# A change to a kernel

A Trainium2 kernel in raw Bass. Each change is traced through the code before it is run; then its result is given, and at the end why.

## The inputs

From the reference program:

~~~python
kernel_name = 'mk_adj_resnorm_d1_adj_r2_8797a3'
_drawn_inputs = setup_inputs
def setup_inputs(seed: int=0):
    np.random.seed(seed)
    _w = jnp.asarray
    def _rec_inputs():
        import jax
        import jax.numpy as jnp
        _gk = jax.random.key(seed)
        x = -0.0002928 + 1 * jax.random.normal(jax.random.fold_in(_gk, 1), (8, 1024, 128), jnp.float32)
        _w = (1.0 + jnp.arange(1024, dtype=jnp.float32)) ** (-0.5)
        _w = _w / _w.mean()
        _pij = jnp.clip(0.0078125 * _w[:, None] * _w[None, :], 0.0, 1.0)
        _a = jax.random.uniform(jax.random.fold_in(_gk, 2), (8, 1024, 1024)) < _pij
        _af = _a.astype(jnp.float32)
        adj = _af
        _nm = jnp.ones((8, 1024), dtype=bool)
        nodemask = jnp.where(_nm, 1.0, 0.0).astype(jnp.float32)
        return (x, adj, nodemask)
    x, adj, nodemask = _rec_inputs()
    def _L0_gnn_setup():
        import jax, jax.numpy as jnp
        import numpy as np
        B, N, C, L = (32, 512, 128, 4)
        def _gru_cell(m, h, w_ih, w_hh, b_ih, b_hh):
            gx = m @ w_ih.T + b_ih
            gh = h @ w_hh.T + b_hh
            xr, xz, xn = jnp.split(gx, 3, axis=-1)
            hr, hz, hn = jnp.split(gh, 3, axis=-1)
            r = jax.nn.sigmoid(xr + hr)
            z = jax.nn.sigmoid(xz + hz)
            n = jnp.tanh(xn + r * hn)
            return (1.0 - z) * n + z * h
        key = jax.random.key(seed)
        ks = jax.random.split(key, 8)
        x = jax.random.normal(ks[0], (B, N, C), dtype=jnp.float32)
        adj = jax.random.randint(ks[1], (B, N, N), 0, 2).astype(jnp.float32)
        mask = jnp.ones((B, N), dtype=jnp.float32)
        s = 1.0 / np.sqrt(C)
        weight = jax.random.uniform(ks[2], (L, C, C), minval=-s, maxval=s, dtype=jnp.float32)
        w_ih = jax.random.uniform(ks[3], (L, 3 * C, C), minval=-s, maxval=s, dtype=jnp.float32)
        w_hh = jax.random.uniform(ks[4], (L, 3 * C, C), minval=-s, maxval=s, dtype=jnp.float32)
        b_ih = jax.random.uniform(ks[5], (L, 3 * C), minval=-s, maxval=s, dtype=jnp.float32)
        b_hh = jax.random.uniform(ks[6], (L, 3 * C), minval=-s, maxval=s, dtype=jnp.float32)
        return {'x': x, 'adj': adj, 'mask': mask, 'weight': weight, 'w_ih': w_ih, 'w_hh': w_hh, 'b_ih': b_ih, 'b_hh': b_hh}
    _L0_gnn_all = _L0_gnn_setup()
    _L0_gnn_in = {k: v for k, v in _L0_gnn_all.items() if k in ('weight', 'w_ih', 'w_hh', 'b_ih', 'b_hh')}
    del _L0_gnn_all
    return {'x': x, 'adj': adj, 'nodemask': nodemask, 'L0_gnn_weight': _L0_gnn_in['weight'], 'L0_gnn_w_ih': _L0_gnn_in['w_ih'], 'L0_gnn_w_hh': _L0_gnn_in['w_hh'], 'L0_gnn_b_ih': _L0_gnn_in['b_ih'], 'L0_gnn_b_hh': _L0_gnn_in['b_hh']}
def setup_inputs(seed=0):
    import zlib
    import numpy as np
    out = dict(_drawn_inputs(seed))
    spreads = {}
    factors = {}
    for name, (base, spread) in spreads.items():
        noise = np.random.default_rng([zlib.crc32(name.encode()), seed]).standard_normal(out[name].shape)
        drawn = base * np.exp(spread * noise) if base else spread * noise
        out[name] = jnp.asarray(drawn.astype(out[name].dtype))
    for name, factor in factors.items():
        out[name] = (out[name] * factor).astype(out[name].dtype)
    return out
~~~

## The kernel

This version passes the check below. Parts that the changes do not touch are left out, as marked.

~~~python
from contextlib import ExitStack
import concourse.bass as bass
from concourse import mybir
F32 = mybir.dt.float32
F32R = mybir.dt.float32r
I32 = mybir.dt.int32
ALU = mybir.AluOpType
ACT = mybir.ActivationFunctionType
AX = mybir.AxisListType
P = 128
EPS = 1e-5
def gnn_kernel(nc, x, adj, nodemask, weight, w_ih, w_hh, b_ih, b_hh, out):
    B, N, C = x.shape
    L = weight.shape[0]
    NB = N // P
    H = N // 2
    HB = NB // 2
    G = 3
    PAIRS = B // 2
    STEPS = 2 * L
    HS = 2 * STEPS
    HS_IN = HS - 4
    LOWBITS = 0xFFF
    ctx = ExitStack()
    with ctx:
        def sb(name, shape, dt=F32):
            return ctx.enter_context(nc.sbuf_tensor(name, shape, dt))
        def sem(name):
            return ctx.enter_context(nc.semaphore(name))
        adj_hi = sb("adj_hi", [P, 2, NB, N], F32R)
# ... lines 31 to 33 left out
        nat_hi = sb("nat_hi", [P, 2, NB, C], F32R)
        nat_lo = sb("nat_lo", [P, 2, NB, C], F32R)
        hT = sb("hT", [P, 2, N])
# ... lines 37 to 40 left out
        work = sb("work", [P, 4, 2, H])
        r_sb, z_sb, t_sb, n_sb = (work[:, i] for i in range(4))
        wx_hi = sb("wx_hi", [P, L, G * C], F32R)
        wx_lo = sb("wx_lo", [P, L, G * C], F32R)
        wh_hi = sb("wh_hi", [P, L, G * C], F32R)
        wh_lo = sb("wh_lo", [P, L, G * C], F32R)
        ident = sb("ident", [P, P])
        ones = sb("ones", [P, P])
        rows = sb("rows", [P, 2, P])
        bias = sb("bias", [P, 2, L * G])
        bsum = sb("bsum", [P, L * G])
        mask = sb("mask", [P, B * NB])
        low = sb("low", [P, N], I32)
        lowf = sb("lowf", [P, 1])
        flag = sb("flag", [P, 1], I32)
# ... lines 56 to 60 left out
        p_S = [ctx.enter_context(nc.psum_tensor(f"p_S{h}", [P, H], F32)) for h in range(2)]
        p_r = ctx.enter_context(nc.psum_tensor("p_r", [P, H], F32))
        p_z = ctx.enter_context(nc.psum_tensor("p_z", [P, H], F32))
        p_hn = ctx.enter_context(nc.psum_tensor("p_hn", [P, H], F32))
        p_xn = ctx.enter_context(nc.psum_tensor("p_xn", [P, H], F32))
        p_tr = [ctx.enter_context(nc.psum_tensor(f"p_tr{h}", [P, HB, P], F32)) for h in range(2)]
        p_start = [[p_S[0], p_S[1], p_r, p_z], [p_hn, p_xn, p_tr[0], p_tr[1]]]
        def flat(t):
            return t[:, :] if len(t.shape) == 2 else t[:, :, :].rearrange("p a b -> p (a b)")
        w_nat = work[:, 0].rearrange("p a b -> p (a b)")[:, 0:L * C].rearrange("p (l d) -> p l d", l=L)
        wih_nat = work[:, 1:3].rearrange("p a b c -> p (a b c)")[:, 0:L * G * C].rearrange("p (q d) -> p q d", q=L * G)
        whh_nat = hT[:, :, :].rearrange("p a b -> p (a b)")[:, 0:L * G * C].rearrange("p (q d) -> p q d", q=L * G)
        wT = y[:, 0].rearrange("p a b -> p (a b)")[:, 0:L * C]
        wihT = y[:, 1].rearrange("p a b -> p (a b)")[:, 0:2 * G * C]
        ident_zero = sem("ident_zero")
        ident_made = sem("ident_made")
        rows_in = sem("rows_in")
        w_in = sem("w_in")
        start_tr = sem("start_tr")
        start_copied = sem("start_copied")
        start_joined = sem("start_joined")
        start_hi = sem("start_hi")
        start_lo = sem("start_lo")
        rows_tr = sem("rows_tr")
        rows_out = sem("rows_out")
        adj_loaded = [sem(f"adj_loaded{j}") for j in range(NB)]
        adj_ready = sem("adj_ready")
        adj_checked = sem("adj_checked")
        low_zero = sem("low_zero")
        x_loaded = [sem(f"x_loaded{s}") for s in range(2)]
        y_loaded = [sem(f"y_loaded{s}") for s in range(2)]
        out_stored = [sem(f"out_stored{s}") for s in range(2)]
        xnat_hi = sem("xnat_hi")
        xnat_lo = sem("xnat_lo")
# ... lines 95 to 97 left out
        s_done = sem("s_done")
# ... lines 99 to 104 left out
        r_act = sem("r_act")
# ... lines 106 to 122 left out
        y_normed = sem("y_normed")
        low_masked = sem("low_masked")
        low_red = sem("low_red")
        low_sum = sem("low_sum")
        flag_made = sem("flag_made")
# ... lines 128 to 144 left out
        CHAIN = 5
# ... lines 146 to 148 left out
        out_v = out.rearrange("b (j p) c -> b p j c", p=P)
        def pairs(eng, body):
            body(0, True, False)
            with eng.Fori(1, PAIRS - 1) as p:
                body(p, False, False)
            body(PAIRS - 1, False, True)
        def general(eng, body, stores=False):
            eng.wait_ge(flag_made, 1)
            with eng.If(eng.value_load(flag[0:1, 0:1], min_val=0, max_val=1) != 0):
                with eng.Fori(0, B) as b:
                    body(b)
                if stores:
                    eng.wait_ge(out_stored[1], 16 * (PAIRS + B))
        def half(h):
            return slice(h * H, (h + 1) * H)
        block = ctx.enter_context(nc.Block())
        @block.sync
        def _(sp):
            sp.dma_start(w_nat, weight.rearrange("l p d -> p l d")).then_inc(w_in, 16)
            sp.dma_start(wih_nat, w_ih.rearrange("l (q p) d -> p (l q) d", p=P)).then_inc(w_in, 16)
            sp.dma_start(whh_nat, w_hh.rearrange("l (q p) d -> p (l q) d", p=P)).then_inc(w_in, 16)
            sp.dma_start(rows[0:L * G, 0, :], b_ih.rearrange("l (q p) -> (l q) p", p=P)).then_inc(rows_in, 16)
            sp.dma_start(rows[L * G:2 * L * G, 0, :], b_hh.rearrange("l (q p) -> (l q) p", p=P)).then_inc(rows_in, 16)
            sp.dma_start(rows[0:B * NB, 1, :], nodemask.rearrange("b (j p) -> (b j) p", p=P)).then_inc(rows_in, 16)
            sp.dma_start(x_in[:, 0], x_v[0]).then_inc(x_loaded[0], 16)
            for j in range(NB):
                sp.dma_start(adj_in[:, j], adj_v[0, j]).then_inc(adj_loaded[j], 16)
            sp.dma_start(x_in[:, 1], x_v[1]).then_inc(x_loaded[1], 16)
            for j in range(NB):
                sp.wait_ge(adj_ready, j + 1)
                sp.wait_ge(adj_checked, j + 1)
                sp.dma_start(adj_in[:, j], adj_v[1, j]).then_inc(adj_loaded[j], 16)
            def next_adj(p, s):
                for j in range(NB):
                    sp.wait_ge(adj_checked, NB * (2 * p + 1 + s) + j + 1)
                    sp.wait_ge(adj_ready, NB * (2 * p + 1 + s) + j + 1)
                    sp.dma_start(adj_in[:, j], adj_v[2 * p + 2 + s, j]).then_inc(adj_loaded[j], 16)
            def store(p, s):
                sp.wait_ge(y_normed, 2 * p + s + 1)
                sp.dma_start(out_v[2 * p + s], y[:, s]).then_inc(out_stored[s], 16)
            def body(p, first, last):
                if first:
                    sp.wait_ge(start_joined, L)
                else:
                    store(p - 1, 1)
                for s in range(2):
                    if not first:
                        sp.wait_ge(out_stored[s], 16 * p)
                    sp.dma_start(y[:, s], x_v[2 * p + s]).then_inc(y_loaded[s], 16)
                if not last:
                    next_adj(p, 0)
                    for s in range(2):
                        sp.wait_ge(x_tr, 4 * p + 2 * s + 2)
                        sp.wait_ge(xnat_lo, 2 * p + s + 1)
                        sp.dma_start(x_in[:, s], x_v[2 * p + 2 + s]).then_inc(x_loaded[s], 16)
                    next_adj(p, 1)
                store(p, 0)
            pairs(sp, body)
            store(PAIRS - 1, 1)
            for s in range(2):
                sp.wait_ge(out_stored[s], 16 * PAIRS)
            def graph(b):
                sp.dma_start(adj_in[:, :, :], adj_v[b].rearrange("j p n -> p j n")).then_inc(g_loaded, 16)
                sp.dma_start(x_in[:, 0], x_v[b]).then_inc(g_loaded, 16)
                sp.wait_ge(out_stored[1], 16 * PAIRS + 16 * b)
                sp.dma_start(y[:, 0], x_v[b]).then_inc(g_loaded, 16)
                sp.wait_ge(g_normed, b + 1)
                sp.dma_start(out_v[b], y[:, 0]).then_inc(out_stored[1], 16)
            general(sp, graph, stores=True)
        @block.tensor
        def _(pe):
            pe.wait_ge(ident_made, 1)
            pe.wait_ge(w_in, 48)
            for l in range(L):
                pw, pi, ph, pj = p_start[l % 2]
                if l >= 2:
                    pe.wait_ge(start_lo, l - 1)
                nc.tensor.transpose(flat(pw)[:, 0:C], w_nat[:, l], ident[:, :])
                for q in range(G):
                    nc.tensor.transpose(flat(pi)[:, q * C:(q + 1) * C], wih_nat[:, G * l + q], ident[:, :])
                for q in range(G):
                    last = nc.tensor.transpose(flat(ph)[:, q * C:(q + 1) * C], whh_nat[:, G * l + q], ident[:, :])
                last.then_inc(start_tr, 1)
                pe.wait_ge(start_copied, l + 1)
                nc.tensor.matmul(flat(pj)[:, 0:G * C], wT[:, l * C:(l + 1) * C],
                                 wihT[:, (l % 2) * G * C:(l % 2 + 1) * G * C],
                                 start=True, stop=True).then_inc(start_joined, 1)
            pe.wait_ge(start_lo, L)
            pe.wait_ge(rows_in, 48)
            nc.tensor.transpose(p_r[:, 0:2 * L * G], rows[0:2 * L * G, 0, :], ident[0:2 * L * G, 0:2 * L * G])
            nc.tensor.transpose(p_z[:, 0:B * NB], rows[0:B * NB, 1, :], ident[0:B * NB, 0:B * NB]).then_inc(rows_tr, 1)
            pe.wait_ge(rows_out, 2)
            def transpose_x(p, s, first):
                pe.wait_ge(x_loaded[s], 16 * (p + 1))
                for h in range(2):
                    if not first:
                        pe.wait_ge(y_added, 4 * (p - 1) + 2 * s + h + 1)
                    elif s == 1:
                        pe.wait_ge(xT_done, h + 1)
                    for i in range(HB):
                        last = nc.tensor.transpose(p_tr[h][:, i, :], x_in[:, s, h * HB + i], ident[:, :])
                    last.then_inc(x_tr, 1)
            def transpose_h(p, g, h):
                pe.wait_ge(h_new, HS * p + 2 * g + h + 1)
                if g == STEPS - 1:
                    pass
                for i in range(HB):
                    n0 = h * H + i * P
                    last = nc.tensor.transpose(p_tr[h][:, i, :], hT[:, g % 2, n0:n0 + P], ident[:, :])
                last.then_inc(h_tr, 1)
            def aggregate(p, g):
                l, s = divmod(g, 2)
                if l == 0:
                    pe.wait_ge(xnat_lo, 2 * p + s + 1)
                else:
                    pe.wait_ge(nat_split, HS_IN * p + 2 * (g - 2) + 2)
                for h in range(2):
                    for j in range(NB):
                        if l == 0 and h == 0:
                            pe.wait_ge(adj_ready, NB * (2 * p + s) + j + 1)
                        for part in (nat_hi, nat_lo):
                            last = nc.tensor.matmul(p_S[h][:, :], part[:, s, j], adj_hi[:, s, j, half(h)],
                                                    start=(j == 0 and part is nat_hi),
                                                    stop=(j == NB - 1 and part is nat_lo))
                    last.then_inc(s_done, 1)
            def product(bank, w, l, q, v, start, stop):
                w_h, w_l = w
                v_h, v_l = v
                cols = slice(q * C, (q + 1) * C)
                nc.tensor.matmul(bank[:, :], w_h[:, l, cols], v_h, start=start, stop=False)
                nc.tensor.matmul(bank[:, :], w_h[:, l, cols], v_l, start=False, stop=False)
                return nc.tensor.matmul(bank[:, :], w_l[:, l, cols], v_h, start=False, stop=stop)
            def gates(p, g, h, first):
# ... lines 282 to 304 left out
                product(p_z, (wx_hi, wx_lo), l, 1, fed, False, True).then_inc(z_done, 1)
            def transpose_former(p, g, h, first):
                if g == 0:
                    if not first:
                        pe.wait_ge(xT_done, 4 * p + h + 1)
                        transpose_h(p - 1, STEPS - 1, h)
                else:
                    if g == 1:
                        pe.wait_ge(xT_done, 4 * p + 2 + h + 1)
                    else:
                        pe.wait_ge(nat_split, HS_IN * p + 2 * (g - 2) + h + 1)
                    transpose_h(p, g - 1, h)
            def body(p, first, last):
                for g in range(STEPS):
                    if g < 2:
                        transpose_x(p, g, first)
                    aggregate(p, g)
                    for h in range(2):
                        transpose_former(p, g, h, first)
                        gates(p, g, h, first)
            pairs(pe, body)
            for h in range(2):
                pe.wait_ge(y_added, 4 * (PAIRS - 1) + h + 1)
                transpose_h(PAIRS - 1, STEPS - 1, h)
            pe.wait_ge(low_red, 1)
            nc.tensor.matmul(p_r[:, 0:1], ones[:, :], lowf[:, 0:1], start=True, stop=True).then_inc(low_sum, 1)
            def graph(b):
                pe.wait_ge(g_loaded, 48 * b + 48)
                for h in range(2):
                    for i in range(HB):
                        last = nc.tensor.transpose(p_tr[h][:, i, :], x_in[:, 0, h * HB + i], ident[:, :])
                    last.then_inc(g_xtr, 1)
                for l in range(L):
                    if l:
                        pe.wait_ge(g_nat, (L - 1) * b + l)
                    for h in range(2):
                        for j in range(NB):
                            last = nc.tensor.matmul(p_S[h][:, :], x_in[:, 0, j], adj_in[:, j, half(h)],
                                                    start=(j == 0), stop=(j == NB - 1))
                        last.then_inc(g_s, 1)
                    for h in range(2):
                        m = 2 * L * b + 2 * l + h
                        if l == 0:
                            pe.wait_ge(g_xT, 2 * b + h + 1)
                        if l or h:
                            pe.wait_ge(g_dve, CHAIN * m)
                        pe.wait_ge(g_s_out, m + 1)
                        for bank, q, fed, state in ((p_r, 0, True, True), (p_z, 1, True, True),
                                                    (p_hn, 2, False, True), (p_xn, 2, True, False)):
                            terms = []
                            if fed:
                                terms += [(w, g_S[:, half(h)]) for w in (wx_hi, wx_lo)]
                            if state:
                                terms += [(w, hT[:, 0, half(h)]) for w in (wh_hi, wh_lo)]
                            for n, (w, v) in enumerate(terms):
                                last = nc.tensor.matmul(bank[:, :], w[:, l, q * C:(q + 1) * C].bitcast(F32), v,
                                                        start=(n == 0), stop=(n == len(terms) - 1))
                        last.then_inc(g_gates, 1)
                    pe.wait_ge(g_dve, CHAIN * (2 * L * b + 2 * l + 2))
                    for j in range(NB):
                        last = nc.tensor.transpose(p_tr[j // HB][:, j % HB, :], hT[:, 0, j * P:(j + 1) * P], ident[:, :])
                    last.then_inc(g_tr, 1)
            general(pe, graph)
        @block.scalar
        def _(act):
            def copy(dst, src):
                return nc.scalar.activation(dst, src, ACT.Copy)
            for l in range(L):
                pw, pi, ph, pj = p_start[l % 2]
                act.wait_ge(start_tr, l + 1)
                copy(wh_hi[:, l], flat(ph)[:, 0:G * C])
                act.wait_ge(start_joined, l + 1)
                copy(wx_hi[:, l], flat(pj)[:, 0:G * C]).then_inc(start_hi, 1)
            def take_adj(p, s, j):
                act.wait_ge(adj_loaded[j], 16 * (2 * p + s + 1))
                copy(adj_hi[:, s, j], adj_in[:, j]).then_inc(adj_ready, 1)
            def split_x(p, s, first):
                act.wait_ge(x_loaded[s], 16 * (p + 1))
                if not first:
                    act.wait_ge(s_done, HS * (p - 1) + 2 * (STEPS - 2 + s) + 2)
                copy(nat_hi[:, s], x_in[:, s]).then_inc(xnat_hi, 1)
            def take_xT(p, s):
                for h in range(2):
                    act.wait_ge(x_tr, 4 * p + 2 * s + h + 1)
                    copy(hT[:, s, half(h)], flat(p_tr[h]))
                    copy(hT_hi[:, s, half(h)], flat(p_tr[h])).then_inc(xT_hi, 1)
            def take_former(p, g, h):
                act.wait_ge(h_tr, HS * p + 2 * g + h + 1)
                copy(nat_hi[:, g % 2, h * HB:(h + 1) * HB], p_tr[h][:, :, :]).then_inc(nat_hi_made, 1)
            def gate(dst, bank, done, made, func, b, p, k):
                act.wait_ge(done, HS * p + k + 1)
                nc.scalar.activation(dst, bank, func, bias=b).then_inc(made, 1)
            def s_high(p, g, h):
                act.wait_ge(s_done, HS * p + 2 * g + h + 1)
                copy(S_hi[:, h], p_S[h][:, :]).then_inc(s_hi_made, 1)
            def h_high(p, g, h):
                act.wait_ge(h_new, HS * p + 2 * g + h + 1)
                copy(hT_hi[:, g % 2, half(h)], hT[:, g % 2, half(h)]).then_inc(h_hi_made, 1)
            def body(p, first, last):
                for g in range(STEPS):
                    l, s = divmod(g, 2)
                    blocks = {0: ((p, 1), ((), (3, 4), (5, 6), (7,))),
                              STEPS - 2: ((p + 1, 0), ((), (0,), (1,), (2, 3, 4))),
                              STEPS - 1: ((p + 1, 0), ((5,), (6,), (7,), ()))}
                    graph_of, places = blocks.get(g, (None, ((),) * 4))
                    if last and g:
                        places = ((),) * 4
                    def fill(n):
                        for j in places[n]:
                            take_adj(*graph_of, j)
                    if l == 0:
                        take_xT(p, s)
                    s_high(p, g, 0)
                    if 1 <= g <= STEPS - 2:
                        h_high(p, g - 1, 1)
                    if g == 0:
                        split_x(p, 1, first)
                    elif g == STEPS - 1 and not last:
                        split_x(p + 1, 0, False)
                    fill(0)
                    s_high(p, g, 1)
                    if 1 <= g <= STEPS - 2:
                        take_former(p, g - 1, 0)
                    fill(1)
                    for h in range(2):
                        k = 2 * g + h
                        gate(r_sb[:, h], p_r[:, :], r_done, r_act, ACT.Sigmoid, bsum[:, G * l:G * l + 1], p, k)
                        gate(z_sb[:, h], p_z[:, :], z_done, z_act, ACT.Sigmoid, bsum[:, G * l + 1:G * l + 2], p, k)
                        if h == 0 and 1 <= g <= STEPS - 2:
                            take_former(p, g - 1, 1)
                        gate(n_sb[:, h], t_sb[:, h], t_add, n_act, ACT.Tanh, bias[:, 0, G * l + 2:G * l + 3], p, k)
                        if h == 0:
                            fill(2)
                    if l < L - 1:
                        h_high(p, g, 0)
                    fill(3)
                    if g == STEPS - 1 and not last:
                        for j in range(3):
                            take_adj(p + 1, 1, j)
            split_x(0, 0, True)
            for j in range(NB):
                take_adj(0, 0, j)
            for j in range(3):
                take_adj(0, 1, j)
            act.wait_ge(rows_out, 2)
            pairs(act, body)
            def graph(b):
                for h in range(2):
                    act.wait_ge(g_xtr, 2 * b + h + 1)
                    copy(hT[:, 0, half(h)], flat(p_tr[h])).then_inc(g_xT, 1)
                for l in range(L):
                    for h in range(2):
                        act.wait_ge(g_s, 2 * L * b + 2 * l + h + 1)
                        copy(g_S[:, half(h)], p_S[h][:, :]).then_inc(g_s_out, 1)
                    for h in range(2):
                        m = 2 * L * b + 2 * l + h
                        act.wait_ge(g_gates, m + 1)
                        nc.scalar.activation(r_sb[:, 0], p_r[:, :], ACT.Sigmoid, bias=bsum[:, G * l:G * l + 1])
                        nc.scalar.activation(z_sb[:, 0], p_z[:, :], ACT.Sigmoid,
                                             bias=bsum[:, G * l + 1:G * l + 2]).then_inc(g_rz, 1)
                        act.wait_ge(g_dve, CHAIN * m + 2)
                        nc.scalar.activation(n_sb[:, 0], t_sb[:, 0], ACT.Tanh,
                                             bias=bias[:, 0, G * l + 2:G * l + 3]).then_inc(g_n, 1)
            general(act, graph)
        @block.vector
        def _(dve):
            def lo(dst, src, hi):
                return nc.vector.tensor_tensor(dst, src, hi.bitcast(F32), ALU.subtract)
            nc.vector.memset(ones[:, :], 1.0)
            nc.vector.memset(low[:, :], 0).then_inc(low_zero, 1)
            dve.wait_ge(low_zero, 1)
            for l in range(L):
                pw, pi, ph, pj = p_start[l % 2]
                dve.wait_ge(start_tr, l + 1)
                if l >= 2:
                    dve.wait_ge(start_joined, l - 1)
                nc.vector.tensor_copy(wT[:, l * C:(l + 1) * C], flat(pw)[:, 0:C])
                nc.vector.tensor_copy(wihT[:, (l % 2) * G * C:(l % 2 + 1) * G * C],
                                      flat(pi)[:, 0:G * C]).then_inc(start_copied, 1)
                dve.wait_ge(start_hi, l + 1)
                lo(wh_lo[:, l], flat(ph)[:, 0:G * C], wh_hi[:, l])
                lo(wx_lo[:, l], flat(pj)[:, 0:G * C], wx_hi[:, l]).then_inc(start_lo, 1)
            dve.wait_ge(rows_tr, 1)
            nc.vector.tensor_copy(bias[:, :, :].rearrange("p a b -> p (a b)"), p_r[:, 0:2 * L * G]).then_inc(rows_out, 1)
            nc.vector.tensor_copy(mask[:, :], p_z[:, 0:B * NB])
            dve.wait_ge(rows_out, 1)
            nc.vector.tensor_tensor(bsum[:, :], bias[:, 0], bias[:, 1], ALU.add).then_inc(rows_out, 1)
            def check_adj(p, s, j, first=False):
                dve.wait_ge(adj_loaded[j], 16 * (2 * p + s + 1))
                if not (first and s == 0 and j == 0):
                    dve.wait_ge(adj_checked, NB * (2 * p + s) + j)
                nc.vector.tensor_tensor(low[:, :], low[:, :], adj_in[:, j].bitcast(I32),
                                        ALU.bitwise_or).then_inc(adj_checked, 1)
            def split_x(p, s):
                dve.wait_ge(xnat_hi, 2 * p + s + 1)
                lo(nat_lo[:, s], x_in[:, s], nat_hi[:, s]).then_inc(xnat_lo, 1)
            def take_xT(p, s):
                for h in range(2):
                    dve.wait_ge(xT_hi, 4 * p + 2 * s + h + 1)
                    lo(hT_lo[:, s, half(h)], flat(p_tr[h]), hT_hi[:, s, half(h)]).then_inc(xT_done, 1)
            def take_former(p, g, h):
                dve.wait_ge(nat_hi_made, HS_IN * p + 2 * g + h + 1)
                lo(nat_lo[:, g % 2, h * HB:(h + 1) * HB], p_tr[h][:, :, :],
                   nat_hi[:, g % 2, h * HB:(h + 1) * HB]).then_inc(nat_split, 1)
# ... lines 509 to 523 left out
            def wait_stats(p, s, h):
                dve.wait_ge(y_stats, 4 * p + 2 * s + h + 1)
            def moments(s, h):
                for j in range(h * HB, (h + 1) * HB):
                    last = nc.vector.bn_aggr(mv[:, s, j], stats[:, j])
                if h == 1:
                    last.then_inc(y_aggr, 1)
            def variance_eps(p, s):
                dve.wait_ge(y_aggr, 2 * p + s + 1)
                nc.vector.tensor_scalar(vare[:, s], mv[:, s, :, 1], EPS, None, ALU.add).then_inc(var_eps, 1)
            def normalise(p, s):
                dve.wait_ge(rstd_made, 2 * p + s + 1)
                for j in range(NB):
                    last = nc.vector.tensor_scalar(y[:, s, j], y[:, s, j], mv[:, s, j, 0:1], rstd[:, s, j:j + 1],
                                                   ALU.subtract, ALU.mult)
                last.then_inc(y_normed, 1)
            def s_low(p, g, h):
                dve.wait_ge(s_hi_made, HS * p + 2 * g + h + 1)
                lo(S_lo[:, h], p_S[h][:, :], S_hi[:, h]).then_inc(s_split, 1)
            def new_state(p, g, h):
                dve.wait_ge(d_mul, HS * p + 2 * g + h + 1)
                nc.vector.tensor_tensor(hT[:, g % 2, half(h)], n_sb[:, h], t_sb[:, h], ALU.add).then_inc(h_new, 1)
            def h_low(p, g, h):
                dve.wait_ge(h_hi_made, HS_IN * p + 2 * g + h + 1)
                lo(hT_lo[:, g % 2, half(h)], hT[:, g % 2, half(h)], hT_hi[:, g % 2, half(h)]).then_inc(h_split, 1)
            def body(p, first, last):
                checks = [(p, 1, j) for j in range(NB)] + [(p + 1, 0, j) for j in range(NB) if not last]
                def fill(g):
                    if g and checks:
                        check_adj(*checks.pop(0))
                for g in range(STEPS):
# ... lines 555 to 557 left out
                        new_state(p, g - 1, 1)
                    elif not first:
                        new_state(p - 1, STEPS - 1, 1)
                    if l == 0:
                        take_xT(p, s)
                    s_low(p, g, 0)
                    if 1 <= g <= STEPS - 2:
                        h_low(p, g - 1, 1)
                    if g == 0:
                        split_x(p, 1)
# ... lines 568 to 571 left out
                    for h in range(2):
# ... lines 573 to 586 left out
                        dve.wait_ge(t_mul, HS * p + k + 1)
                        nc.vector.tensor_tensor(t_sb[:, h], p_xn[:, :], t_sb[:, h], ALU.add).then_inc(t_add, 1)
                        if h == 0:
                            if ended:
# ... lines 591 to 598 left out
                    if l < L - 1:
                        h_low(p, g, 0)
                    fill(g)
                    if g == 0 and not first:
                        normalise(p - 1, 1)
                    elif g == STEPS - 1:
                        normalise(p, 0)
            split_x(0, 0)
            for j in range(NB):
                check_adj(0, 0, j, True)
            pairs(dve, body)
            new_state(PAIRS - 1, STEPS - 1, 1)
            for h in range(2):
                residual(PAIRS - 1, 1, h)
                wait_stats(PAIRS - 1, 1, h)
                moments(1, h)
            variance_eps(PAIRS - 1, 1)
            normalise(PAIRS - 1, 1)
            dve.wait_ge(adj_checked, B * NB)
            nc.vector.tensor_scalar(low[:, :], low[:, :], LOWBITS, None, ALU.bitwise_and).then_inc(low_masked, 1)
            dve.wait_ge(low_masked, 1)
            nc.vector.tensor_reduce(lowf[:, :], low[:, :], AX.X, ALU.max).then_inc(low_red, 1)
            dve.wait_ge(low_sum, 1)
            nc.vector.tensor_scalar(flag[:, :], p_r[:, 0:1], 0.0, None, ALU.is_gt).then_inc(flag_made, 1)
            def graph(b):
                for l in range(L):
                    for h in range(2):
# ... lines 626 to 630 left out
                        dve.wait_ge(g_dve, CHAIN * m + 1)
                        nc.vector.tensor_tensor(t, p_xn[:, :], t, ALU.add).then_inc(g_dve, 1)
                        dve.wait_ge(g_n, m + 1)
                        nc.vector.tensor_tensor(t, hT[:, 0, half(h)], n, ALU.subtract).then_inc(g_dve, 1)
                        dve.wait_ge(g_dve, CHAIN * m + 3)
                        nc.vector.tensor_tensor(t, z, t, ALU.mult).then_inc(g_dve, 1)
# ... lines 637 to 667 left out
        def _(pool):
            nc.gpsimd.memset(ident[:, :], 0.0).then_inc(ident_zero, 1)
            pool.wait_ge(ident_zero, 1)
            nc.gpsimd.affine_select(out=ident[:, :], in_=ident[:, :], compare_op=ALU.not_equal, fill=1.0,
                                    base=0, pattern=[[-1, P]], channel_multiplier=1).then_inc(ident_made, 1)
            nc.gpsimd.memset(mhalf[:, :], -0.5)
            def inverse_deviation(p, s):
                pool.wait_ge(var_eps, 2 * p + s + 1)
                nc.gpsimd.tensor_tensor(rstd[:, s], vare[:, s], mhalf[:, :], ALU.pow).then_inc(rstd_made, 1)
            def body(p, first, last):
                for g in range(STEPS):
                    l, s = divmod(g, 2)
                    for h in range(2):
                        k = 2 * g + h
                        if h == 1 and g == 0 and not first:
                            inverse_deviation(p - 1, 1)
                        if h == 1 and g == STEPS - 1:
                            inverse_deviation(p, 0)
                        pool.wait_ge(n_act, HS * p + k + 1)
                        nc.gpsimd.tensor_tensor(t_sb[:, h], hT[:, s, half(h)], n_sb[:, h],
                                                ALU.subtract).then_inc(d_sub, 1)
                        pool.wait_ge(d_sub, HS * p + k + 1)
                        nc.gpsimd.tensor_tensor(t_sb[:, h], z_sb[:, h], t_sb[:, h],
                                                ALU.mult).then_inc(d_mul, 1)
            pairs(pool, body)
            inverse_deviation(PAIRS - 1, 1)
            def graph(b):
                pool.wait_ge(g_var, b + 1)
                nc.gpsimd.tensor_tensor(rstd[:, 0], vare[:, 0], mhalf[:, :], ALU.pow).then_inc(g_rstd, 1)
            general(pool, graph)
_INS = ['x', 'adj', 'nodemask', 'L0_gnn_weight', 'L0_gnn_w_ih', 'L0_gnn_w_hh', 'L0_gnn_b_ih', 'L0_gnn_b_hh']
def kernel(**inputs):
# ... lines 700 to 705 left out
    for name in _INS:
        a = _np.ascontiguousarray(inputs[name])
        arrays[f"in_{name}_dram"] = a
        args.append(nc.dram_tensor(f"in_{name}_dram", a.shape, _mybir.dt.from_np(a.dtype), kind="ExternalInput").ap())
    out = nc.dram_tensor("out_0_dram", inputs["x"].shape, _mybir.dt.float32, kind="ExternalOutput").ap()
# ... lines 711 to 714 left out
~~~

## The check

Each version is built for the chip and then run in the instruction-level simulator with its race detector on. The run must end, and the outputs must be finite and agree with the reference within bounds. A version can fail by a data race, a semaphore race, a deadlock, NaN or inf, wrong values, a read of memory that it has not written, or a refusal by the build. The simulator fills memory that was never written with NaN and refuses most reads of bytes that still belong to an earlier tile. The race detector takes semaphore waits and drains, with what follows from them, as order. Queue order serves between TensorE's matmuls and transposes, except in the row-tile case below; on another engine it does not order a compute instruction's write after an earlier compute instruction's read, whatever the distance. It also counts as data races, when nothing orders them, two engines on one PSUM bank and 32-partition quadrant, reads included; two matmuls from different row tiles of one tiling mode into one bank and quadrant; and two Pool instructions in which different Q7 cores both read or both write the same 16 partitions, the cores being counted from each operand's start partition. A wait on an engine's compute instruction covers its earlier compute instructions. Most reads of SBUF or PSUM bytes last written under another tensor's name are refused, padding included.

## Change 1, to the kernel above

~~~diff
--- before.py
+++ after.py
@@ -45,8 +45,9 @@
         wh_hi = sb("wh_hi", [P, L, G * C], F32R)
         wh_lo = sb("wh_lo", [P, L, G * C], F32R)
         ident = sb("ident", [P, P])
-        ones = sb("ones", [P, P])
-        rows = sb("rows", [P, 2, P])
+        ones = sb("ones", [P, 1])
+        act_scratch = sb("act_scratch", [P, 1])
+        w_tr = sb("w_tr", [P, 2, (1 + G) * C])
         bias = sb("bias", [P, 2, L * G])
         bsum = sb("bsum", [P, L * G])
         mask = sb("mask", [P, B * NB])
@@ -64,18 +65,17 @@
         p_hn = ctx.enter_context(nc.psum_tensor("p_hn", [P, H], F32))
         p_xn = ctx.enter_context(nc.psum_tensor("p_xn", [P, H], F32))
         p_tr = [ctx.enter_context(nc.psum_tensor(f"p_tr{h}", [P, HB, P], F32)) for h in range(2)]
-        p_start = [[p_S[0], p_S[1], p_r, p_z], [p_hn, p_xn, p_tr[0], p_tr[1]]]
+        p_start = [(p_S[0], p_S[1], p_hn), (p_r, p_z, p_xn)]
         def flat(t):
-            return t[:, :] if len(t.shape) == 2 else t[:, :, :].rearrange("p a b -> p (a b)")
-        w_nat = work[:, 0].rearrange("p a b -> p (a b)")[:, 0:L * C].rearrange("p (l d) -> p l d", l=L)
-        wih_nat = work[:, 1:3].rearrange("p a b c -> p (a b c)")[:, 0:L * G * C].rearrange("p (q d) -> p q d", q=L * G)
-        whh_nat = hT[:, :, :].rearrange("p a b -> p (a b)")[:, 0:L * G * C].rearrange("p (q d) -> p q d", q=L * G)
-        wT = y[:, 0].rearrange("p a b -> p (a b)")[:, 0:L * C]
-        wihT = y[:, 1].rearrange("p a b -> p (a b)")[:, 0:2 * G * C]
+            return t[:, :, :].rearrange("p a b -> p (a b)")
+        places_start = [work[:, 0:2].rearrange("p a b c -> p (a b c)")[:, 0:N], hT[:, 1],
+                        y[:, 0].rearrange("p a b -> p (a b)"), y[:, 1].rearrange("p a b -> p (a b)")]
+        w_nat = [t[:, 0:(1 + 2 * G) * C].rearrange("p (q d) -> p q d", d=C) for t in places_start]
+        bias_rows, mask_rows = (t[:, N - P:N] for t in places_start[0:2])
         ident_zero = sem("ident_zero")
         ident_made = sem("ident_made")
         rows_in = sem("rows_in")
-        w_in = sem("w_in")
+        w_in = [sem(f"w_in{l}") for l in range(L)]
         start_tr = sem("start_tr")
         start_copied = sem("start_copied")
         start_joined = sem("start_joined")
@@ -87,6 +87,7 @@
         adj_ready = sem("adj_ready")
         adj_checked = sem("adj_checked")
         low_zero = sem("low_zero")
+        ones_made = sem("ones_made")
         x_loaded = [sem(f"x_loaded{s}") for s in range(2)]
         y_loaded = [sem(f"y_loaded{s}") for s in range(2)]
         out_stored = [sem(f"out_stored{s}") for s in range(2)]
@@ -153,6 +154,7 @@
                 body(p, False, False)
             body(PAIRS - 1, False, True)
         def general(eng, body, stores=False):
+            eng.wait_ge(y_normed, B)
             eng.wait_ge(flag_made, 1)
             with eng.If(eng.value_load(flag[0:1, 0:1], min_val=0, max_val=1) != 0):
                 with eng.Fori(0, B) as b:
@@ -164,12 +166,15 @@
         block = ctx.enter_context(nc.Block())
         @block.sync
         def _(sp):
-            sp.dma_start(w_nat, weight.rearrange("l p d -> p l d")).then_inc(w_in, 16)
-            sp.dma_start(wih_nat, w_ih.rearrange("l (q p) d -> p (l q) d", p=P)).then_inc(w_in, 16)
-            sp.dma_start(whh_nat, w_hh.rearrange("l (q p) d -> p (l q) d", p=P)).then_inc(w_in, 16)
-            sp.dma_start(rows[0:L * G, 0, :], b_ih.rearrange("l (q p) -> (l q) p", p=P)).then_inc(rows_in, 16)
-            sp.dma_start(rows[L * G:2 * L * G, 0, :], b_hh.rearrange("l (q p) -> (l q) p", p=P)).then_inc(rows_in, 16)
-            sp.dma_start(rows[0:B * NB, 1, :], nodemask.rearrange("b (j p) -> (b j) p", p=P)).then_inc(rows_in, 16)
+            def load_layer(l):
+                sp.dma_start(w_nat[l][:, 0], weight[l]).then_inc(w_in[l], 16)
+                sp.dma_start(w_nat[l][:, 1:1 + G], w_ih[l].rearrange("(q p) d -> p q d", p=P)).then_inc(w_in[l], 16)
+                sp.dma_start(w_nat[l][:, 1 + G:], w_hh[l].rearrange("(q p) d -> p q d", p=P)).then_inc(w_in[l], 16)
+            for l in range(L):
+                load_layer(l)
+            sp.dma_start(bias_rows[0:L * G], b_ih.rearrange("l (q p) -> (l q) p", p=P)).then_inc(rows_in, 16)
+            sp.dma_start(bias_rows[L * G:2 * L * G], b_hh.rearrange("l (q p) -> (l q) p", p=P)).then_inc(rows_in, 16)
+            sp.dma_start(mask_rows[0:B * NB], nodemask.rearrange("b (j p) -> (b j) p", p=P)).then_inc(rows_in, 16)
             sp.dma_start(x_in[:, 0], x_v[0]).then_inc(x_loaded[0], 16)
             for j in range(NB):
                 sp.dma_start(adj_in[:, j], adj_v[0, j]).then_inc(adj_loaded[j], 16)
@@ -188,7 +193,7 @@
                 sp.dma_start(out_v[2 * p + s], y[:, s]).then_inc(out_stored[s], 16)
             def body(p, first, last):
                 if first:
-                    sp.wait_ge(start_joined, L)
+                    sp.wait_ge(start_tr, L)
                 else:
                     store(p - 1, 1)
                 for s in range(2):
@@ -218,26 +223,31 @@
         @block.tensor
         def _(pe):
             pe.wait_ge(ident_made, 1)
-            pe.wait_ge(w_in, 48)
-            for l in range(L):
-                pw, pi, ph, pj = p_start[l % 2]
+            def transpose_weights(l):
+                pi, ph, pj = p_start[l % 2]
+                pe.wait_ge(w_in[l], 48)
                 if l >= 2:
                     pe.wait_ge(start_lo, l - 1)
-                nc.tensor.transpose(flat(pw)[:, 0:C], w_nat[:, l], ident[:, :])
+                nc.tensor.transpose(ph[:, G * C:(G + 1) * C], w_nat[l][:, 0], ident[:, :])
                 for q in range(G):
-                    nc.tensor.transpose(flat(pi)[:, q * C:(q + 1) * C], wih_nat[:, G * l + q], ident[:, :])
+                    nc.tensor.transpose(pi[:, q * C:(q + 1) * C], w_nat[l][:, 1 + q], ident[:, :])
                 for q in range(G):
-                    last = nc.tensor.transpose(flat(ph)[:, q * C:(q + 1) * C], whh_nat[:, G * l + q], ident[:, :])
+                    last = nc.tensor.transpose(ph[:, q * C:(q + 1) * C], w_nat[l][:, 1 + G + q], ident[:, :])
                 last.then_inc(start_tr, 1)
+            def join_weights(l):
+                pi, ph, pj = p_start[l % 2]
                 pe.wait_ge(start_copied, l + 1)
-                nc.tensor.matmul(flat(pj)[:, 0:G * C], wT[:, l * C:(l + 1) * C],
-                                 wihT[:, (l % 2) * G * C:(l % 2 + 1) * G * C],
+                nc.tensor.matmul(pj[:, 0:G * C], w_tr[:, l % 2, 0:C], w_tr[:, l % 2, C:],
                                  start=True, stop=True).then_inc(start_joined, 1)
+            transpose_weights(0)
+            for l in range(L):
+                if l + 1 < L:
+                    transpose_weights(l + 1)
+                join_weights(l)
             pe.wait_ge(start_lo, L)
             pe.wait_ge(rows_in, 48)
-            nc.tensor.transpose(p_r[:, 0:2 * L * G], rows[0:2 * L * G, 0, :], ident[0:2 * L * G, 0:2 * L * G])
-            nc.tensor.transpose(p_z[:, 0:B * NB], rows[0:B * NB, 1, :], ident[0:B * NB, 0:B * NB]).then_inc(rows_tr, 1)
-            pe.wait_ge(rows_out, 2)
+            nc.tensor.transpose(p_hn[:, 0:2 * L * G], bias_rows[0:2 * L * G], ident[0:2 * L * G, 0:2 * L * G])
+            nc.tensor.transpose(p_xn[:, 0:B * NB], mask_rows[0:B * NB], ident[0:B * NB, 0:B * NB]).then_inc(rows_tr, 1)
             def transpose_x(p, s, first):
                 pe.wait_ge(x_loaded[s], 16 * (p + 1))
                 for h in range(2):
@@ -256,8 +266,20 @@
                     n0 = h * H + i * P
                     last = nc.tensor.transpose(p_tr[h][:, i, :], hT[:, g % 2, n0:n0 + P], ident[:, :])
                 last.then_inc(h_tr, 1)
-            def aggregate(p, g):
+            def aggregate(p, g, first):
                 l, s = divmod(g, 2)
+                if first and l == 0:
+                    pe.wait_ge(xnat_lo, s + 1)
+                    for j in range(NB):
+                        pe.wait_ge(adj_ready, NB * s + j + 1)
+                        for h in range(2):
+                            nc.tensor.matmul(p_S[h][:, :], nat_hi[:, s, j], adj_hi[:, s, j, half(h)],
+                                             start=(j == 0), stop=False)
+                            last = nc.tensor.matmul(p_S[h][:, :], nat_lo[:, s, j], adj_hi[:, s, j, half(h)],
+                                                    start=False, stop=(j == NB - 1))
+                            if j == NB - 1:
+                                last.then_inc(s_done, 1)
+                    return
                 if l == 0:
                     pe.wait_ge(xnat_lo, 2 * p + s + 1)
                 else:
@@ -318,16 +340,19 @@
                 for g in range(STEPS):
                     if g < 2:
                         transpose_x(p, g, first)
-                    aggregate(p, g)
+                    aggregate(p, g, first)
+                    if g == 0 and first:
+                        pe.wait_ge(rows_out, 2)
                     for h in range(2):
                         transpose_former(p, g, h, first)
                         gates(p, g, h, first)
             pairs(pe, body)
+            pe.wait_ge(low_red, 1)
+            pe.wait_ge(r_act, HS * PAIRS)
+            nc.tensor.matmul(p_r[0:1, 0:1], lowf[:, 0:1], ones[:, 0:1], start=True, stop=True).then_inc(low_sum, 1)
             for h in range(2):
                 pe.wait_ge(y_added, 4 * (PAIRS - 1) + h + 1)
                 transpose_h(PAIRS - 1, STEPS - 1, h)
-            pe.wait_ge(low_red, 1)
-            nc.tensor.matmul(p_r[:, 0:1], ones[:, :], lowf[:, 0:1], start=True, stop=True).then_inc(low_sum, 1)
             def graph(b):
                 pe.wait_ge(g_loaded, 48 * b + 48)
                 for h in range(2):
@@ -369,12 +394,16 @@
         def _(act):
             def copy(dst, src):
                 return nc.scalar.activation(dst, src, ACT.Copy)
+            act.wait_ge(ones_made, 1)
+            nc.scalar.activation(act_scratch[:, :], ones[:, :], ACT.Sigmoid)
+            def split_weights(l):
+                pi, ph, pj = p_start[l % 2]
+                act.wait_ge(start_tr, l + 1)
+                copy(wh_hi[:, l], ph[:, 0:G * C])
+                act.wait_ge(start_joined, l + 1)
+                copy(wx_hi[:, l], pj[:, 0:G * C]).then_inc(start_hi, 1)
             for l in range(L):
-                pw, pi, ph, pj = p_start[l % 2]
-                act.wait_ge(start_tr, l + 1)
-                copy(wh_hi[:, l], flat(ph)[:, 0:G * C])
-                act.wait_ge(start_joined, l + 1)
-                copy(wx_hi[:, l], flat(pj)[:, 0:G * C]).then_inc(start_hi, 1)
+                split_weights(l)
             def take_adj(p, s, j):
                 act.wait_ge(adj_loaded[j], 16 * (2 * p + s + 1))
                 copy(adj_hi[:, s, j], adj_in[:, j]).then_inc(adj_ready, 1)
@@ -403,7 +432,8 @@
             def body(p, first, last):
                 for g in range(STEPS):
                     l, s = divmod(g, 2)
-                    blocks = {0: ((p, 1), ((), (3, 4), (5, 6), (7,))),
+                    blocks = {0: ((p, 1), ((), (0, 1), (2, 3, 4), (5, 6, 7)) if first
+                                  else ((), (3, 4), (5, 6), (7,))),
                               STEPS - 2: ((p + 1, 0), ((), (0,), (1,), (2, 3, 4))),
                               STEPS - 1: ((p + 1, 0), ((5,), (6,), (7,), ()))}
                     graph_of, places = blocks.get(g, (None, ((),) * 4))
@@ -412,7 +442,7 @@
                     def fill(n):
                         for j in places[n]:
                             take_adj(*graph_of, j)
-                    if l == 0:
+                    if l == 0 and not (first and g == 0):
                         take_xT(p, s)
                     s_high(p, g, 0)
                     if 1 <= g <= STEPS - 2:
@@ -442,10 +472,9 @@
                         for j in range(3):
                             take_adj(p + 1, 1, j)
             split_x(0, 0, True)
+            take_xT(0, 0)
             for j in range(NB):
                 take_adj(0, 0, j)
-            for j in range(3):
-                take_adj(0, 1, j)
             act.wait_ge(rows_out, 2)
             pairs(act, body)
             def graph(b):
@@ -470,23 +499,29 @@
         def _(dve):
             def lo(dst, src, hi):
                 return nc.vector.tensor_tensor(dst, src, hi.bitcast(F32), ALU.subtract)
-            nc.vector.memset(ones[:, :], 1.0)
+            nc.vector.memset(ones[:, :], 1.0).then_inc(ones_made, 1)
             nc.vector.memset(low[:, :], 0).then_inc(low_zero, 1)
             dve.wait_ge(low_zero, 1)
-            for l in range(L):
-                pw, pi, ph, pj = p_start[l % 2]
+            def copy_weights(l):
+                pi, ph, pj = p_start[l % 2]
                 dve.wait_ge(start_tr, l + 1)
                 if l >= 2:
                     dve.wait_ge(start_joined, l - 1)
-                nc.vector.tensor_copy(wT[:, l * C:(l + 1) * C], flat(pw)[:, 0:C])
-                nc.vector.tensor_copy(wihT[:, (l % 2) * G * C:(l % 2 + 1) * G * C],
-                                      flat(pi)[:, 0:G * C]).then_inc(start_copied, 1)
+                nc.vector.tensor_copy(w_tr[:, l % 2, 0:C], ph[:, G * C:(G + 1) * C])
+                nc.vector.tensor_copy(w_tr[:, l % 2, C:], pi[:, 0:G * C]).then_inc(start_copied, 1)
+            copy_weights(0)
+            for l in range(L):
+                pi, ph, pj = p_start[l % 2]
+                if l == 0:
+                    copy_weights(1)
                 dve.wait_ge(start_hi, l + 1)
-                lo(wh_lo[:, l], flat(ph)[:, 0:G * C], wh_hi[:, l])
-                lo(wx_lo[:, l], flat(pj)[:, 0:G * C], wx_hi[:, l]).then_inc(start_lo, 1)
+                lo(wh_lo[:, l], ph[:, 0:G * C], wh_hi[:, l])
+                lo(wx_lo[:, l], pj[:, 0:G * C], wx_hi[:, l]).then_inc(start_lo, 1)
+                if l + 2 < L:
+                    copy_weights(l + 2)
             dve.wait_ge(rows_tr, 1)
-            nc.vector.tensor_copy(bias[:, :, :].rearrange("p a b -> p (a b)"), p_r[:, 0:2 * L * G]).then_inc(rows_out, 1)
-            nc.vector.tensor_copy(mask[:, :], p_z[:, 0:B * NB])
+            nc.vector.tensor_copy(bias[:, :, :].rearrange("p a b -> p (a b)"), p_hn[:, 0:2 * L * G]).then_inc(rows_out, 1)
+            nc.vector.tensor_copy(mask[:, :], p_xn[:, 0:B * NB])
             dve.wait_ge(rows_out, 1)
             nc.vector.tensor_tensor(bsum[:, :], bias[:, 0], bias[:, 1], ALU.add).then_inc(rows_out, 1)
             def check_adj(p, s, j, first=False):
@@ -546,6 +581,11 @@
             def h_low(p, g, h):
                 dve.wait_ge(h_hi_made, HS_IN * p + 2 * g + h + 1)
                 lo(hT_lo[:, g % 2, half(h)], hT[:, g % 2, half(h)], hT_hi[:, g % 2, half(h)]).then_inc(h_split, 1)
+            def mask_low():
+                dve.wait_ge(adj_checked, B * NB)
+                nc.vector.tensor_scalar(low[:, :], low[:, :], LOWBITS, None, ALU.bitwise_and).then_inc(low_masked, 1)
+                dve.wait_ge(low_masked, 1)
+                nc.vector.tensor_reduce(lowf[:, :], low[:, :], AX.X, ALU.max).then_inc(low_red, 1)
             def body(p, first, last):
                 checks = [(p, 1, j) for j in range(NB)] + [(p + 1, 0, j) for j in range(NB) if not last]
                 def fill(g):
@@ -558,9 +598,11 @@
                         new_state(p, g - 1, 1)
                     elif not first:
                         new_state(p - 1, STEPS - 1, 1)
-                    if l == 0:
+                    if l == 0 and not (first and g == 0):
                         take_xT(p, s)
                     s_low(p, g, 0)
+                    if g < 2 and not first:
+                        normalise(p - 1, g)
                     if 1 <= g <= STEPS - 2:
                         h_low(p, g - 1, 1)
                     if g == 0:
@@ -599,27 +641,23 @@
                     if l < L - 1:
                         h_low(p, g, 0)
                     fill(g)
-                    if g == 0 and not first:
-                        normalise(p - 1, 1)
-                    elif g == STEPS - 1:
-                        normalise(p, 0)
+                    if last and g == STEPS // 2:
+                        mask_low()
             split_x(0, 0)
+            take_xT(0, 0)
             for j in range(NB):
                 check_adj(0, 0, j, True)
             pairs(dve, body)
             new_state(PAIRS - 1, STEPS - 1, 1)
+            dve.wait_ge(low_sum, 1)
+            nc.vector.tensor_scalar(flag[0:1, :], p_r[0:1, 0:1], 0.0, None, ALU.is_gt).then_inc(flag_made, 1)
             for h in range(2):
                 residual(PAIRS - 1, 1, h)
                 wait_stats(PAIRS - 1, 1, h)
                 moments(1, h)
             variance_eps(PAIRS - 1, 1)
-            normalise(PAIRS - 1, 1)
-            dve.wait_ge(adj_checked, B * NB)
-            nc.vector.tensor_scalar(low[:, :], low[:, :], LOWBITS, None, ALU.bitwise_and).then_inc(low_masked, 1)
-            dve.wait_ge(low_masked, 1)
-            nc.vector.tensor_reduce(lowf[:, :], low[:, :], AX.X, ALU.max).then_inc(low_red, 1)
-            dve.wait_ge(low_sum, 1)
-            nc.vector.tensor_scalar(flag[:, :], p_r[:, 0:1], 0.0, None, ALU.is_gt).then_inc(flag_made, 1)
+            for s in range(2):
+                normalise(PAIRS - 1, s)
             def graph(b):
                 for l in range(L):
                     for h in range(2):
@@ -679,16 +717,16 @@
                     l, s = divmod(g, 2)
                     for h in range(2):
                         k = 2 * g + h
-                        if h == 1 and g == 0 and not first:
-                            inverse_deviation(p - 1, 1)
-                        if h == 1 and g == STEPS - 1:
-                            inverse_deviation(p, 0)
                         pool.wait_ge(n_act, HS * p + k + 1)
                         nc.gpsimd.tensor_tensor(t_sb[:, h], hT[:, s, half(h)], n_sb[:, h],
                                                 ALU.subtract).then_inc(d_sub, 1)
                         pool.wait_ge(d_sub, HS * p + k + 1)
                         nc.gpsimd.tensor_tensor(t_sb[:, h], z_sb[:, h], t_sb[:, h],
                                                 ALU.mult).then_inc(d_mul, 1)
+                    if g == 0 and not first:
+                        inverse_deviation(p - 1, 1)
+                    elif g == STEPS - 1:
+                        inverse_deviation(p, 0)
             pairs(pool, body)
             inverse_deviation(PAIRS - 1, 1)
             def graph(b):
~~~

### Trace

1. The diff in order.
- SBUF: `ones` shrinks to [P,1], `rows` goes, and `act_scratch` [P,1] and `w_tr` [P,2,512] come.
- `p_start` becomes (p_S0, p_S1, p_hn) and (p_r, p_z, p_xn). `places_start` puts layers 0 to 3 in work[:,0], hT[:,1], y[:,0] and y[:,1]. The bias and mask rows use the last 128 columns of the first two.
- Semaphores: `w_in` becomes a list, `ones_made` is new, and `general` also waits `y_normed` ≥ B.
- SP loads per layer, and the first y load waits `start_tr` ≥ L.
- PE splits the start into `transpose_weights` and `join_weights`. The rows go to p_hn and p_xn, `aggregate` has a first-pair form, and the low sum writes p_r[0:1,0:1] before the last transposes.
- ACT has a Sigmoid warm-up, `split_weights`, an early `take_xT(0,0)` and a new adj schedule.
- DVE has `copy_weights`, an early `take_xT`, `mask_low` in the last body, later `normalise` calls, and a flag on partition 0.
- Pool moves `inverse_deviation` to the end of a step.

2. Weight places. A layer takes 7*128 = 896 columns of 1024, and the rows start at 896, so the two are disjoint. y[:,0] and y[:,1] are refilled after `sp.wait_ge(start_tr, L)`, and the increment sits on layer 3's last transpose, which covers layer 2's. work[:,0] and hT[:,1] are next written by ACT after `act.wait_ge(rows_out, 2)`, which follows `rows_tr`. Of hT, the early `take_xT(0, 0)` writes hT[:,0] only. Closed.

3. Does each transpose or join overwrite a live bank? `transpose_weights(2)` waits `start_lo` ≥ 1, so layer 0's `lo` reads of p_S1 and p_hn are done, and the copies precede them on DVE. `join_weights(2)` comes later on PE. w_tr slot 0 is rewritten at l=2 after `start_joined` ≥ 1. These PE/DVE orders hold.

4. Who reads bank `ph`, and in what order? For l=0, ph is p_S1. PE writes columns 0:384 (w_hh) and 384:512 (weight), then raises `start_tr` to 1.
- ACT: `act.wait_ge(start_tr, l + 1)` then `copy(wh_hi[:, l], ph[:, 0:G * C])`.
- DVE: `dve.wait_ge(start_tr, l + 1)` then `nc.vector.tensor_copy(w_tr[:, l % 2, 0:C], ph[:, G * C:(G + 1) * C])`.

H = 512 fp32 is 2048 bytes, so both column ranges lie in one bank, on all 128 partitions and so in all four quadrants. In the old version the weight transpose went to its own bank `pw`, so DVE read pw and pi while ACT read ph.

5. Can any wait order these two reads? DVE's later `start_copied` leads to PE's join and `start_joined`, which ACT waits on only after its wh_hi copy. DVE waits `start_hi` only after its copy. ACT's earlier `ones_made` wait precedes both and orders neither. So at l=0 the ACT read and the DVE read of p_S1 are both released by `start_tr` = 1 with nothing between them.

At l=1, ACT waits `start_tr` ≥ 2 after its l=0 work, which needed `start_joined` ≥ 1, hence copy 0. Copy 1 on p_z still has no order with ACT's p_z copy.

At l=2, DVE's copy follows layer 0's `lo`, and ACT's l=2 copy follows `start_joined` = 2, hence copy 1. Copy 2 is again unordered with it. At l=3 the pattern repeats.

The Trainium skill's PSUM page says that ScalarE-read against VectorE-read of one bank and quadrant raises the collision even at disjoint columns. The check counts reads too. This is a finding.

6. Space. Growth is 4096 + 4 + 4 − 512 − 1024 = 2568 bytes, counting `ones` at 4. Shapes implied by uses, in KiB: adj_hi 64, adj_in 32, x_in 8, nat 16, hT 8, hT_hi and hT_lo 16, y 8, S_hi and S_lo 8, work 16, weights 24, low 4. That makes 204 KiB, or 208896 bytes. Adding ident 512, w_tr 4096 and roughly 900 bytes of small buffers gives about 214400, against 212992 for 208 KiB. The Trainium skill's SBUF page calls that figure approximate. Several declarations and the construction of `nc` are left out, so an unseen alias or scratch size could decide it. This remains a real possibility of a refusal, not a proof.

7. First pair on PE. The rows transposes use p_hn and p_xn after `start_lo` ≥ L. `transpose_x(0,0)` uses p_tr, which the start no longer touches. The first `aggregate` writes p_S0 and p_S1, whose readers ended by `start_lo` = 4. Gates follow `rows_out` ≥ 2, so p_hn and p_xn are drained first. The two accumulations alternate between separate banks, so one group's start flag does not clear the other's bits.

8. Does the ACT order stall? ACT waits `x_tr` for x before copying adj. PE issues those transposes after the rows and before the first adj wait, so ACT proceeds. In the first body ACT fills (0,1) blocks 0 to 7 during g=0, before PE needs them at g=1. Closed.

9. `mask_low` waits `adj_checked` ≥ 64 after `fill(4)` of the last body, where eight checks are queued. Printed fills give one per step from g=1; the other fill calls are left out. A middle body must place 16 checks over g=1 to 7, more than two per step on average, so eight by g=4 is plausible but unprinted.

10. The low sum: lhsT lowf [128,1] and rhs ones [128,1] give [1,1]. p_r is free after `pe.wait_ge(r_act, HS * PAIRS)`. Only flag[0:1] is written, and only flag[0:1,0:1] is read. Legal and ordered.

11. Normalise and store. `normalise(p-1,0)` runs at g=0 and needs `rstd_made`, which Pool gives at the end of pair p−1. `normalise(p-1,1)` at g=1 needs Pool's g=0 tail. SP's `store(p-1,0)` and `store(p-1,1)` precede the y reloads, and the next adj slot-1 loads were issued earlier. No cycle shows in the printed lines. `y_normed` reaches 8 = B, so `general` passes.

12. Forecast. The unordered ACT and DVE reads of p_S1 at layer 0, made when the weight transpose was packed into `ph`, are certain from the printed waits and are met near the start of the run. A space refusal would come earlier but depends on unseen lines. A data race on a PSUM bank is the forecast.

Verdict before the run: it fails with a data race (chance of passing: 9 in 100).

### Result

The version was refused by the build.

~~~text
AssertionError: ran out of SBUF while allocating tensor low (dt.int32[128, 1024]); need 4096B, have 2944B (base=226400, top=229344)
  line 749, in kernel: gnn_kernel(nc, *args, out)
  line 54, in gnn_kernel: low = sb("low", [P, N], I32)
  line 27, in sb: return ctx.enter_context(nc.sbuf_tensor(name, shape, dt))
~~~

## Trying a fix

The build stops at `low`: 4096 bytes per partition needed, 2944 left between `base=226400` and `top=229344`, so 1152 are missing. Step 6 only left this open, and against another limit. The change adds `w_tr` (2*512*4 = 4096) and `act_scratch` (4), and saves 508 on `ones` and 1024 on `rows`: 2568 more. Since `lowf`, `flag` and left-out lines likely allocate after `low`, freeing 1152 is not enough. `w_tr` needs bytes that idle during the start. `hT[:, 0]` has exactly 4096, and its first later writer, `take_xT(0, 0)`, waits for `x_tr`, which follows every join on PE. Step 5's collision stands behind the refusal: here the weight transpose is moved out of `ph`. Columns 384:512 of `pi` are free, and only DVE reads that bank.

~~~diff
--- before.py
+++ after.py
@@ -48,5 +48,4 @@
         ones = sb("ones", [P, 1])
         act_scratch = sb("act_scratch", [P, 1])
-        w_tr = sb("w_tr", [P, 2, (1 + G) * C])
         bias = sb("bias", [P, 2, L * G])
         bsum = sb("bsum", [P, L * G])
@@ -73,4 +72,5 @@
         w_nat = [t[:, 0:(1 + 2 * G) * C].rearrange("p (q d) -> p q d", d=C) for t in places_start]
         bias_rows, mask_rows = (t[:, N - P:N] for t in places_start[0:2])
+        w_tr = hT[:, 0].rearrange("p (l d) -> p l d", l=2)
         ident_zero = sem("ident_zero")
         ident_made = sem("ident_made")
@@ -229,5 +229,5 @@
                 if l >= 2:
                     pe.wait_ge(start_lo, l - 1)
-                nc.tensor.transpose(ph[:, G * C:(G + 1) * C], w_nat[l][:, 0], ident[:, :])
+                nc.tensor.transpose(pi[:, G * C:(G + 1) * C], w_nat[l][:, 0], ident[:, :])
                 for q in range(G):
                     nc.tensor.transpose(pi[:, q * C:(q + 1) * C], w_nat[l][:, 1 + q], ident[:, :])
@@ -508,5 +508,5 @@
                 if l >= 2:
                     dve.wait_ge(start_joined, l - 1)
-                nc.vector.tensor_copy(w_tr[:, l % 2, 0:C], ph[:, G * C:(G + 1) * C])
+                nc.vector.tensor_copy(w_tr[:, l % 2, 0:C], pi[:, G * C:(G + 1) * C])
                 nc.vector.tensor_copy(w_tr[:, l % 2, C:], pi[:, 0:G * C]).then_inc(start_copied, 1)
             copy_weights(0)
~~~

Without `w_tr` the total is 1528 bytes below the passing kernel's, so `low` and what follows should fit. ACT alone reads `ph` until `start_hi`, and DVE alone reads `pi`. The view in `hT[:, 0]` is disjoint from layer 1's weights in `hT[:, 1]`, and its reuse is ordered through PE. The remaining risk lies in left-out lines: the number of checks before `mask_low`, and the later `normalise` calls against residual work. That risk is moderate. Chance of passing: 77 in 100.

The patched version passed the check.

The run confirms that the kernel with `w_tr` in `hT[:, 0]` builds and passes; the patched version was not run on a chip. The patch cures the space fault, adds no wait and keeps both slots of `w_tr`; it gives up only the separate allocation. The move of the weight transpose from `ph` to `pi` was not tested alone, so the collision of step 5 rests on the printed waits. That `lowf` and `flag` follow `low` is printed; that left-out tensors do was a guess.

## Why change 1 failed

All tensors that are allocated together must fit below the top that the message gives, and a view of an existing tensor costs nothing. Before the change `wT` and `wihT` were views of `y`, so the transposed weights took no space of their own. The change put layers 2 and 3 into `y[:, 0]` and `y[:, 1]` and gave `w_tr` its own allocation.

On a chip. The build refuses this version, so no program exists and nothing reaches a chip.

The trace in hindsight. Step 6 nearly reached the fault and step 12 gave it up: "A space refusal would come earlier but depends on unseen lines."

Step 6 had 2568 B of growth and about 214400 B against 212992 B. The message's top is 32 B under 224 KiB, so its base likely includes the 16 KiB scratch that the SBUF page subtracts. Less 16384, the tensors through `low` would need 214112 B against 212960. Step 6's total was thus close, and already over. It was discounted for possible aliases and an "approximate" limit, although the passing kernel's total, 2568 B less, fitted. A refusal also precedes any race.

The race of steps 4 and 5 fits the code, but no run showed it, since the build stopped first. The patched version lacks it: the weight transpose and its DVE copy now use `pi`, which ACT does not read during the start, and DVE reads `ph` only after `start_hi`.

To carry over. When a change adds to the SBUF allocations of a kernel whose implied total leaves little more room than the addition takes, finish the byte sum and let an overrun outrank any race, because the build is met first.
